# A change to a kernel

A Trainium2 kernel in raw Bass. Each change is traced through the code before it is run; then its result is given, and at the end why.

## The inputs

From the reference program:

~~~python
kernel_name = 'mk_macaron_d1_jaxref_r4_be4fd2'
~~~

The reference program's inputs, by name, type and shape:

~~~text
L0_attn_x: float32 [2, 4096, 256]
L0_attn_Wq: float32 [256, 256]
L0_attn_Wk: float32 [256, 256]
L0_attn_Wv: float32 [256, 256]
L0_attn_Wb: float32 [256, 4]
L0_attn_conv_q_w: float32 [256, 1, 4]
L0_attn_conv_k_w: float32 [256, 1, 4]
L0_attn_conv_v_w: float32 [256, 1, 4]
L0_attn_rms_w: float32 [64]
L0_attn_Wo: float32 [256, 256]
L0_ffn_gate_w: float32 [256, 8]
L0_ffn_w1: float32 [8, 256, 128]
L0_ffn_w2: float32 [8, 128, 256]
L0_ffn_w3: float32 [8, 256, 128]
~~~

## The kernel

This version passes the check below. Parts that the changes do not touch are left out, as marked.

~~~python
from contextlib import ExitStack
import concourse.bass as bass
from concourse import mybir
P = 128
B, L, DM = 2, 4096, 256
NT = B * L // P
KC = DM // P
E, HF = 8, 128
TPB = 4
TB = TPB * P
H, D, KW = 4, 64, 4
PR = H // 2
NB = NT // TPB
GB = 8
# ... lines 15 to 29 left out
def wait(eng, sem, value):
    if not (isinstance(value, int) and value <= 0):
        eng.wait_ge(sem, value)
# ... lines 33 to 66 left out
def ffn(nc, name, src, xrows, sums, others_of, kept, fresh, first_stage):
    ctx = ExitStack()
    with ctx:
# ... lines 70 to 80 left out
        before = sb("before", [P, P])
        ones = sb("ones", [P, P])
# ... lines 83 to 110 left out
        upto8 = sb("upto8", [P, 2, 2 * GB, E])
        choice = picked[:, :, GB:]
# ... lines 113 to 115 left out
        row = sb("row", [P, 2, GB, E])
# ... lines 117 to 149 left out
        both = pt("both", [P, 2, KC, TB])
# ... lines 151 to 174 left out
        PICK, ROWS = 11, 5
# ... lines 176 to 187 left out
        def table_row(k, which, engine, most):
            _, got = nc.values_load_multi_w_load_instructions(
                tab[0:1, which, TPB * k:TPB * (k + 1)], engines=[engine], min_val=0, max_val=most,
                skip_runtime_bounds_check_because="the table holds sums of at most seven ones, and rows of the lists")
# ... lines 192 to 245 left out
        def _(pe):
# ... lines 247 to 255 left out
            def logits(m, h):
# ... lines 257 to 259 left out
                for j in range(TPB):
                    c = (TPB * h + j) * E
                    for q in range(KC):
                        last = pe.matmul(lg[:, c:c + E], xT[:, h, q, j * P:(j + 1) * P], gws[:, q, :],
                                         start=(h == 0 and j == 0 and q == 0), stop=(q == KC - 1),
                                         skip_group_check=True)
                last.then_inc(lg_done, 1)
            def positions(m):
                pe.wait_ge(consts, CONSTS)
                pe.wait_ge(mask_ready, m + 1)
                wait(pe, row_part, ROWS * m)
                pe.matmul(pos[:, 0:2 * GB * E], before[:], choice.rearrange("p r j e -> p r (j e)"),
                          start=True, stop=False, skip_group_check=True)
                pe.matmul(pos[:, 0:2 * GB * E], ones[:],
                          upto8[:, :, GB - 1:2 * GB - 1].rearrange("p r j e -> p r (j e)"),
                          start=False, stop=True, skip_group_check=True)
                pe.matmul(pos[:, 2 * GB * E:2 * (GB + 1) * E], ones[:], upto8[:, :, 2 * GB - 1, :],
                          start=False, stop=True, skip_group_check=True).then_inc(pos_done, 1)
# ... lines 278 to 287 left out
            def up(k, experts):
# ... lines 289 to 292 left out
                for j in range(TPB):
                    for t, (a, b) in enumerate(TERMS):
                        for q in range(KC):
                            last = pe.matmul(hp[:, j, :], (xhi, xlo)[b][:, k % 2, q, j * P:(j + 1) * P],
                                             ws[:, bass.ds(experts[j], 1), a, q].rearrange("p o d -> p (o d)"),
                                             start=(j % 2 == 0 and t == 0 and q == 0), stop=(t == 2 and q == KC - 1),
                                             skip_group_check=True)
# ... lines 300 to 309 left out
            def down(k, experts):
# ... lines 311 to 313 left out
                for j in range(TPB):
                    for t, (a, b) in enumerate(TERMS):
                        last = pe.matmul(yb[:, j, :], (hhi, hlo)[b][:, k % 2, j * P:(j + 1) * P],
                                         ws[:, bass.ds(experts[j], 1), a, 2].rearrange("p o d -> p (o d)"),
                                         start=(j % 2 == 0 and t == 0), stop=(t == 2), skip_group_check=True)
                last.then_inc(down_done, 1)
            if first_stage:
# ... lines 321 to 326 left out
                for m in range(NG):
# ... lines 328 to 330 left out
                    positions(m)
# ... lines 332 to 351 left out
        def _(dve):
# ... lines 353 to 372 left out
            def choose(m):
                n = PICK * m
# ... lines 375 to 386 left out
                dve.tensor_tensor(choice[:, 0], first[:], over(rank1[:]), ALU.is_equal).then_inc(pick, 1)
                dve.wait_ge(pick, n + 3)
                dve.scalar_tensor_tensor(others[:], choice[:, 0], -3.0e38, lsub[:, :, 0:E], ALU.mult, ALU.add)\
# ... lines 390 to 399 left out
                dve.tensor_tensor(choice[:, 1], ranked[:], over(rank2[:]), ALU.is_equal).then_inc(pick, 1)
                dve.wait_ge(pick, n + 9)
                dve.tensor_tensor(upto2[:, :, GB:], choice, picked[:, :, GB - 1:2 * GB - 1], ALU.add).then_inc(pick, 1)
# ... lines 403 to 406 left out
                dve.tensor_tensor(upto8[:, :, GB:], upto4[:, :, GB:], upto4[:, :, GB - 4:2 * GB - 4], ALU.add)\
# ... lines 408 to 424 left out
            def places(m):
                n = ROWS * m
                dve.wait_ge(pos_done, m + 1)
                dve.tensor_tensor(row[:], pos[:, 0:2 * GB * E].rearrange("p (r j e) -> p r j e", r=2, e=E),
# ... lines 429 to 433 left out
                dve.tensor_tensor(chosen[:], choice, row[:], ALU.mult).then_inc(row_part, 1)
# ... lines 435 to 439 left out
            def tile_table():
                end = nextrow[:, NG % 2] if first_stage else kept.ends[:]
                if first_stage:
                    dve.wait_ge(row_part, ROWS * NG)
# ... lines 444 to 508 left out
            if first_stage:
# ... lines 510 to 512 left out
                for buf in (picked, upto2, upto4, upto8):
# ... lines 514 to 554 left out
        def _(act):
# ... lines 556 to 559 left out
            def exps(m):
                act.wait_ge(pick, PICK * m + 5)
# ... lines 562 to 568 left out
            def scaled(k):
# ... lines 570 to 574 left out
                for j in range(TPB):
                    row = xin[:, k % 5, j]
                    last = act.activation(xs[:, k % 2, j], row[:, 0:DM], ACT.Identity, scale=row[:, c:c + 1],
                                          bias=row[:, c + 1:c + 2])
# ... lines 579 to 632 left out
        def _(pool):
# ... lines 634 to 639 left out
            def scatter(m):
                pool.wait_ge(row_part, ROWS * (m + 1))
# ... lines 642 to 649 left out
            def put(k):
                pool.wait_ge(to_ready, k + 1)
                wait_results(pool, k + 1)
                adds = k >= NSP and others_of is None
# ... lines 654 to 662 left out
            if first_stage:
# ... lines 664 to 669 left out
                pool.memset(before[:], 1.0).then_inc(consts, 1)
                pool.wait_ge(consts, 1)
                pool.affine_select(out=before[:], in_=before[:], compare_op=ALU.is_ge, fill=0.0, base=-1,
                                   pattern=[[1, P]], channel_multiplier=-1).then_inc(consts, 1)
                pool.memset(ones[:], 1.0).then_inc(consts, 1)
# ... lines 675 to 699 left out
def attention(nc, name, src, others_of, mid_x, dst, xrows, n_dram, i_dram, r_dram, kept, fresh):
    ctx = ExitStack()
    NS = L // P
# ... lines 703 to 706 left out
    with ctx:
# ... lines 708 to 777 left out
        before = sb("before", [P, P])
        ones = sb("ones", [P, P])
# ... lines 780 to 802 left out
        upto8 = sb("upto8", [P, 2, 2 * GB, E])
        choice = picked[:, :, GB:]
        lsum = sb("lsum", [P, GB])
        scl = sb("scl", [P, 2, GB])
        row = sb("row", [P, 2, GB, E])
# ... lines 808 to 815 left out
        sc = pt("sc", [P, 2, 512])
# ... lines 817 to 844 left out
        (gT_done, gT_ready, glg_done, glg_read, gstats_part, gmv_ready, gvar_ready, grstd_ready, gnorm_part, gpick,
         gmask_ready, gexp_ready, gscl_part, gscl_ready, gpos_done, grow_part, grow_made, xg_loaded, gscattered) = (
            sem(n) for n in ("gT_done", "gT_ready", "glg_done", "glg_read", "gstats_part", "gmv_ready", "gvar_ready",
                             "grstd_ready", "gnorm_part", "gpick", "gmask_ready", "gexp_ready", "gscl_part",
                             "gscl_ready", "gpos_done", "grow_part", "grow_made", "xg_loaded", "gscattered"))
# ... lines 850 to 856 left out
        SOLVE = 2 * SB - 2
        R16 = 16 * 6
        ZEROED = 10
        NORM, PICK, ROWS = 4, 13, 5
        def after(f):
            m, par, turn = f
            return m + 1, (par + 1) % 4, turn + par % 2
        def steps_of(eng, body):
            def go(i, c, f, g, t, s, u, v):
                body(*(((4 * i + c + d), (c + d) % 4, 2 * i + (c + d) // 2) if on else None
                       for d, on in ((3, f), (2, g), (1, t), (0, s), (-1, u))),
                     ((i - 1 if c > 0 else i - 2), c) if v else None)
            for c in range(1, 4):
                go(-1, c, True, c > 1, c > 2, False, False, False)
            for i in range(2):
                for c in range(4):
                    go(i, c, True, True, True, True, i + c > 0, i > 0 and c > 0)
            with eng.Fori(2, NS // 4 - 1) as i:
                for c in range(4):
                    go(i, c, True, True, True, True, True, True)
# ... lines 877 to 883 stand in the diff
                wait(sp, sem, value)
                pass_by(sp, passed)
            def store_x(f):
                m, par, _ = f
                hold(x_ready, m + 1)
                sp.dma_start(mid_v[m], xin[:, par]).then_inc(x_stored, 16)
            def load_residual(st):
                m, par, _ = st
                hold(stored, 16 * (m - 1))
                hold(gT_done, m - 1)
                hold(gmv_ready, m - 1)
                hold(x_stored, 16 * (m + 1))
                sp.dma_start(xres[:, par % 2], mid_v[m]).then_inc(res_loaded, 16)
            def store_result(st):
                m, par, _ = st
                hold(y_read, m + 1)
                sp.dma_start(o_v[m], xres[:, par % 2]).then_inc(stored, 16)
            def load_batch(v):
                n = v[0]
                hold(stored, 64 * (n + 1))
# ... lines 904 to 936 left out
            def body(f, g, t, s, u, v):
                more = f and not (isinstance(f[0], int) and f[0] + 1 >= NS)
# ... lines 939 to 955 left out
            hold(stored, 16 * NS)
            hold(gscattered, 16 * 2 * NT)
        @block.tensor
        def _(pe):
# ... lines 960 to 968 left out
            def project(out, w, col, start):
                for k, (a, b) in enumerate(TERMS):
                    for q in range(KC):
                        last = pe.matmul(out, w[:, a, q, col], (xhi, xlo)[b][:, q, :], skip_group_check=True,
# ... lines 973 to 1013 left out
            def gram(g, q):
# ... lines 1015 to 1017 left out
                for s in range(2):
# ... lines 1019 to 1021 left out
                    for h in range(2):
                        last = pe.matmul(tp[:, s, h * 2 * P:(h + 1) * 2 * P], kx[:, q, s, h, :],
                                         kq[:, par, q, s], start=(h == 0), stop=True, skip_group_check=True)
                    last.then_inc(gram_done[s], 1)
            def first_products16(t):
                m, par, _ = t
                pe.wait_ge(r16_ready, R16 * (m + 1))
                for s in range(2):
                    pe.wait_ge(gram_read[s], min(PR * (m + 2), PR * NS) if isinstance(m, int) else PR * (m + 2))
                pe.wait_ge(n16_ready, m + 1)
                for i in range(4):
                    last = pe.matmul(tp[:, 0, i * P:(i + 1) * P], n16[:, i], r16b[:, i],
                                     start=(i == 0), stop=True, skip_group_check=True)
                last.then_inc(x16_done, 1)
            def second_products16(t):
                m, par, _ = t
                pe.wait_ge(x16_ready, m + 1)
                for i in range(4):
                    last = pe.matmul(tp[:, 1, 0:P], i16[:, i], x16[:, i], start=(i == 0), stop=(i == 3),
                                     skip_group_check=True)
                last.then_inc(u16_done, 1)
            def first_products32(t):
# ... lines 1044 to 1054 left out
                for s in range(2):
                    for j in range(2):
                        last = pe.matmul(tp[:, 0, (2 * s + j) * P:(2 * s + j + 1) * P],
                                         n32[:, s, j], r32b[:, j, s],
                                         start=(s == 0 and j == 0), stop=True, skip_group_check=True)
                last.then_inc(x32_done, 1)
            def second_products32(t):
# ... lines 1062 to 1064 left out
                for s in range(2):
                    for j in range(2):
                        last = pe.matmul(tp[:, 0, s * P:(s + 1) * P], i32[:, s, j], x32[:, s, j],
                                         start=(s == 0 and j == 0), stop=(j == 1), skip_group_check=True)
                last.then_inc(u32_done, 1)
            def first_products64(t):
# ... lines 1071 to 1074 left out
                for s in range(2):
                    for h in range(H):
                        pe.transpose(tp[0:64, s, h * 64:(h + 1) * 64], tu[0:64, s, h, 0:64], ident[0:64, 0:64])
                    for h in range(H):
                        last = pe.matmul(tp[0:64, s, 2 * P + h * 64:2 * P + (h + 1) * 64],
                                         nn[:, par % 2, s, h, 0:64], tu[:, s, h, P // 2:],
                                         start=(h == 0), stop=True, skip_group_check=True)
                    last.then_inc(tx_done[s], 1)
            def second_products64(t):
                m, par, _ = t
                for s in range(2):
                    pe.wait_ge(tx_ready[s], m + 1)
                    pass_by(pe, passed)
                    for h in range(H):
                        last = pe.matmul(tp[0:64, s, h * 64:(h + 1) * 64], tt[0:64, s, h], x64[0:64, s, h],
                                         start=(h == 0), stop=True, skip_group_check=True)
                    last.then_inc(u64_done[s], 1)
            def column_sums():
                pe.wait_ge(g_set, 3)
                pe.wait_ge(g_loaded, 16)
                for q in range(KC):
                    last = pe.matmul(sc[:, 1, 0:E], ones[:], gws[:, q, :], start=(q == 0), stop=(q == KC - 1),
                                     skip_group_check=True)
                last.then_inc(colsum_done, 1)
            def gate_turn(u):
                m, par, _ = u
                pe.wait_ge(y_read, m + 1)
                for s in range(2):
                    pe.wait_ge(s_ready[s], m + 3 if not isinstance(m, int) else min(m + 3, NS + 1))
                pass_by(pe, passed)
                for q in range(KC):
                    for s in range(2):
                        last = pe.transpose(sc[:, 0, (2 * q + s) * P:(2 * q + s + 1) * P],
                                            xres[:, par % 2, s, q * P:(q + 1) * P], ident[:])
                last.then_inc(gT_done, 1)
            def gate_products(u):
                m = u[0]
                pe.wait_ge(gT_ready, m + 1)
                wait(pe, glg_read, m)
                for s in range(2):
                    for q in range(KC):
# ... lines 1116 to 1129 stand in the diff
            def state_in(st, v):
# ... lines 1131 to 1141 stand in the diff
                    last.then_inc(ks_done[s], 1)
            def out_in(st):
                m, par, _ = st
                wait(pe, y_read, m)
                for s in range(2):
                    for r in range(PR):
                        pe.matmul(ob[:, s * DM + r * P:s * DM + (r + 1) * P], kq[:, par, r, s, 1, :],
                                  state[:, s, r, :], start=(s == 0 and r == 0), stop=False, skip_group_check=True)
            def mids(st):
                m, par, _ = st
                for s in range(2):
                    pe.wait_ge(r_ready[s], m + 1)
                    pe.wait_ge(tc_ready[s], m + 1)
                    for h in range(H):
                        r = h // 2
                        last = pe.matmul(sc[:, s, h * P:(h + 1) * P], tc[:, s, h, :], vn[:, par, s, r * P:(r + 1) * P],
                                         start=(h == 0), stop=True, skip_group_check=True)
                    last.then_inc(mid_done[s], 1)
            def state_out(st):
                m, par, _ = st
                for s in range(2):
                    pe.wait_ge(mid_ready[s], m + 1)
                    mm = mid[:, s].rearrange("p h (g d) -> p (h g) d", d=D)
                    for r in range(PR):
                        last = pe.matmul(sc[:, s, r * P:(r + 1) * P], ktok[:, par, s, r * P:(r + 1) * P],
                                         mm[:, 4 * r:4 * r + 4:3, :], start=(r == 0), stop=True,
                                         skip_group_check=True)
                    last.then_inc(ds_done[s], 1)
            def outputs(st):
                m, par, _ = st
                for s in range(2):
                    pe.wait_ge(mid_ready[s], m + 1)
                    for h in range(H):
                        r = h // 2
                        last = pe.matmul(ob[:, s * DM + r * P:s * DM + (r + 1) * P], at[:, par, s, h, :],
                                         mid[:, s, h, :], start=False, stop=(h % 2 == 1), skip_group_check=True)
# ... lines 1178 to 1186 left out
            def out_project(st):
# ... lines 1188 to 1190 left out
                for s in range(2):
                    for k, (a, b) in enumerate(TERMS):
                        for r in range(PR):
                            last = pe.matmul(ob[:, s * DM:(s + 1) * DM], (othi, otlo)[b][:, r, s, :], wos[:, a, r, :],
                                             start=(s == 0 and k == 0 and r == 0), stop=(k == 2 and r == PR - 1),
                                             skip_group_check=True)
                last.then_inc(y_done, 1)
            def body(f, g, t, s, u, v):
                if s:
                    state_in(s, v)
                if g:
                    if isinstance(g[0], int) and g[0] == 0:
# ... lines 1203 to 1217 left out
                    qkv(f, 0)
                    beta_rows(f)
                if t:
                    second_products16(t)
                if f:
                    qkv(f, 1)
                if t:
                    first_products32(t)
                if s:
                    out_turn(s)
                if f:
                    qkv(f, 2)
                if t:
                    second_products32(t)
                if f:
                    beta_turn(f)
                if s:
                    state_out(s)
                if t:
# ... lines 1237 to 1251 stand in the diff
        @block.vector
        def _(dve):
            def norm_stats(f):
                m, par, turn = f
                dve.wait_ge(x_ready, m + 1)
                wait(dve, xn_ready, m)
                for s in range(2):
                    dve.bn_stats(stats[:, s, :], xin[:, par, s, :]).then_inc(stats_part, 1)
                dve.wait_ge(stats_part, 2 * (m + 1))
                pass_by(dve, passed)
                for s in range(2):
                    last = dve.bn_aggr(mv[:, s, :], stats[:, s, :])
                last.then_inc(stats_ready, 1)
            def norm_in(f):
                m, par, turn = f
                dve.wait_ge(rstd_ready, m + 1)
                wait(dve, xT_done, m)
                for s in range(2):
                    last = dve.tensor_scalar(xn[:, s, :], xin[:, par, s, :], mv[:, s, 0:1], rstd[:, s:s + 1],
                                             ALU.subtract, ALU.mult)
                last.then_inc(xn_ready, 1)
            def x_low(f):
                m = f[0]
                dve.wait_ge(xhi_ready, m + 1)
                dve.tensor_tensor(xlo[:].rearrange("p c t -> p (c t)"), fr[:, 0, :],
                                  xhi[:].rearrange("p c t -> p (c t)").bitcast(F32), ALU.subtract).then_inc(xlo_ready, 1)
# ... lines 1278 to 1370 left out
            def remainder(st):
                m, par, _ = st
                for s in range(2):
                    dve.wait_ge(ks_done[s], m + 1)
                    dve.wait_ge(vn_ready, m + 1)
                    dve.tensor_tensor(vn[:, par, s, :], vn[:, par, s, :], sc[:, s, 0:DM], ALU.subtract)\
                       .then_inc(r_ready[s], 1)
            def state_add(st):
                m = st[0]
                for s in range(2):
                    dve.wait_ge(ds_done[s], m + 1)
                    d = sc[:, s, 0:DM].rearrange("p (r c) -> p r c", c=P)
# ... lines 1383 to 1401 left out
                m = st[0]
                dve.wait_ge(othi_ready, m + 1)
                dve.tensor_tensor(otlo[:].rearrange("p r s t -> p (r s t)"), ob[:],
                                  othi[:].rearrange("p r s t -> p (r s t)").bitcast(F32), ALU.subtract)\
                   .then_inc(otlo_ready, 1)
            def residual(st):
                m, par, _ = st
                dve.wait_ge(y_done, m + 1)
                dve.wait_ge(res_loaded, 16 * (m + 1))
                x = xres[:, par % 2].rearrange("p s d -> p (s d)")
                dve.tensor_tensor(x, ob[:], x, ALU.add).then_inc(y_read, 1)
            def gate_stats(u):
                m, par, _ = u
                dve.wait_ge(y_read, m + 1)
                pass_by(dve, passed)
                for s in range(2):
                    dve.bn_stats(gstats[:, s, :], xres[:, par % 2, s, :]).then_inc(gstats_part, 1)
                dve.wait_ge(gstats_part, 2 * (m + 1))
                pass_by(dve, passed)
                for s in range(2):
                    last = dve.bn_aggr(gmv[:, par, s, :], gstats[:, s, :])
                last.then_inc(gmv_ready, 1)
            def gate_products_out(u):
                m, par, _ = u
                dve.wait_ge(glg_done, m + 1)
                dve.tensor_copy(glg[:, 2 * par:2 * par + 2].rearrange("p j e -> p (j e)"), sc[:, 1, 0:2 * E])\
                   .then_inc(glg_read, 1)
            def over(t):
                return t.unsqueeze(2).broadcast_to([P, GB, E])
            def of_tiles(t):
                return t.unsqueeze(1).broadcast_to([P, GB, E])
            def gate_norm(v):
                n = v[0]
                if isinstance(n, int) and n == 0:
                    dve.wait_ge(g_set, 6)
                    dve.wait_ge(colsum_ready, 1)
                    dve.wait_ge(zeroed, 1 + ZEROED)
                dve.wait_ge(grstd_ready, n + 1)
                pass_by(dve, passed)
                dve.tensor_tensor(gshift[:].rearrange("p (c s) -> p c s", s=2), gmv[:, :, :, 0],
                                  grstd[:].rearrange("p (c s) -> p c s", s=2), ALU.mult).then_inc(gnorm_part, 1)
                dve.wait_ge(glg_read, 4 * (n + 1))
                dve.tensor_tensor(gscaled[:], glg[:], over(grstd[:]), ALU.mult).then_inc(gnorm_part, 1)
                dve.wait_ge(gnorm_part, NORM * n + 1)
# ... lines 1446 to 1452 stand in the diff
                dve.tensor_reduce(lmax[:], gnormed[:], AX.X, ALU.max).then_inc(gpick, 1)
                dve.wait_ge(gpick, k + 1)
                wait(dve, gexp_ready, n)
                dve.tensor_tensor(lsub[:, :, 0:E], gnormed[:], over(lmax[:]), ALU.subtract).then_inc(gpick, 1)
                dve.wait_ge(gpick, k + 2)
                dve.scalar_tensor_tensor(first[:], lsub[:, :, 0:E], 0.0, of_tiles(rank[:]), ALU.is_ge, ALU.mult)\
                   .then_inc(gpick, 1)
                dve.wait_ge(gpick, k + 3)
                dve.tensor_reduce(rank1[:], first[:], AX.X, ALU.max).then_inc(gpick, 1)
# ... lines 1462 to 1467 stand in the diff
                dve.wait_ge(gpick, k + 6)
                dve.tensor_reduce(lsub[:, :, E], others[:], AX.X, ALU.max).then_inc(gpick, 1)
                dve.wait_ge(gpick, k + 7)
                dve.tensor_tensor(second[:], others[:], over(lsub[:, :, E]), ALU.is_equal).then_inc(gpick, 1)
                dve.wait_ge(gpick, k + 8)
                dve.tensor_tensor(ranked[:], second[:], of_tiles(rank[:]), ALU.mult).then_inc(gpick, 1)
                dve.wait_ge(gpick, k + 9)
# ... lines 1475 to 1480 stand in the diff
                dve.tensor_tensor(upto4[:, :, GB:], upto2[:, :, GB:], upto2[:, :, GB - 2:2 * GB - 2], ALU.add)\
                   .then_inc(gpick, 1)
                dve.wait_ge(gpick, k + 13)
                dve.tensor_tensor(upto8[:, :, GB:], upto4[:, :, GB:], upto4[:, :, GB - 4:2 * GB - 4], ALU.add)\
                   .then_inc(gmask_ready, 1)
            def gate_scores(v):
                n = v[0]
                dve.wait_ge(gexp_ready, n + 1)
                dve.tensor_reduce(lsum[:], lexp[:, :, 0:E], AX.X, ALU.add).then_inc(gscl_part, 1)
                dve.wait_ge(gscl_part, 2 * n + 1)
                dve.reciprocal(scl[:, 0], lsum[:]).then_inc(gscl_part, 1)
                dve.wait_ge(gscl_part, 2 * n + 2)
                dve.tensor_tensor(scl[:, 1], lexp[:, :, E], scl[:, 0], ALU.mult).then_inc(gscl_ready, 1)
            def gate_row_ends(v):
                n = v[0]
                factors, addends = (xg[:, :, DM + 1 + k:DM + 5:2] for k in range(2))
                scores = scl[:].rearrange("p r j -> p j r")
                wait(dve, gscattered, 16 * 2 * GB * n)
                pass_by(dve, passed)
                dve.tensor_scalar(xg[:, :, DM], xg[:, :, DM], 4.0 * P, None, ALU.add).then_inc(grow_made, 1)
                dve.wait_ge(gscl_ready, n + 1)
                dve.tensor_tensor(factors, scores, grstd[:].unsqueeze(2).broadcast_to([P, GB, 2]), ALU.mult)\
                   .then_inc(grow_made, 1)
                dve.scalar_tensor_tensor(addends, scores, -1.0, gshift[:].unsqueeze(2).broadcast_to([P, GB, 2]),
# ... lines 1505 to 1514 stand in the diff
                   .then_inc(grow_part, 1)
                dve.wait_ge(grow_part, ROWS * n + 2)
                dve.tensor_tensor(chosen[:], choice, row[:], ALU.mult).then_inc(grow_part, 1)
                dve.wait_ge(grow_part, ROWS * n + 3)
                dve.tensor_reduce(slot[:], chosen[:], AX.X, ALU.add).then_inc(grow_part, 1)
                dve.wait_ge(grow_part, ROWS * n + 4)
                wait(dve, gscattered, 16 * 2 * GB * n)
                dve.tensor_copy(slots[:], slot[:]).then_inc(grow_part, 1)
            def column_sums_out():
                dve.wait_ge(colsum_done, 1)
                dve.tensor_copy(colsum[:], sc[:, 1, 0:E]).then_inc(colsum_ready, 1)
            def clear_buffers():
                for s in range(2):
                    dve.memset(state[:, s], 0.0).then_inc(s_ready[s], 1)
                for buf in (mid, r16b, i16, i32, tu, r32b):
                    dve.memset(buf[:], 0.0).then_inc(zeroed, 1)
                for buf in (picked, upto2, upto4, upto8):
                    dve.memset(buf[:, :, 0:GB], 0.0).then_inc(zeroed, 1)
            def add_experts(f):
                m, par, turn = f
                dve.wait_ge(x_loaded[par % 2], 32 * (turn + 1))
                wait(dve, x_ready, m)
                pass_by(dve, passed)
                dve.tensor_tensor(xin[:, par], xin[:, par], yin[:, par % 2], ALU.add).then_inc(x_ready, 1)
            add_experts((0, 0, 0))
            norm_stats((0, 0, 0))
            norm_in((0, 0, 0))
            dve.memset(raw[:], 0.0).then_inc(zeroed, 1)
            dve.wait_ge(zeroed, 1)
            def body(f, g, t, s, u, v):
                more = f and not (isinstance(f[0], int) and f[0] + 1 >= NS)
                if g:
                    if isinstance(g[0], int) and g[0] == 0:
                        dve.wait_ge(masks, 1)
                    gram_out(g, 0)
                if f:
                    history(f)
                if s:
# ... lines 1553 to 1565 stand in the diff
                    add_experts(after(f))
                if t:
                    first_out16(t)
                if more:
                    norm_stats(after(f))
                if t:
                    second_out16(t)
                if s:
                    out_scale(s)
                if f:
                    conv(f, 0, 1)
                    conv(f, 0, 2, 3)
                if t:
                    first_out32(t)
                if f:
                    conv(f, 1, 1, 2)
                if t:
                    second_out32(t)
                if s:
                    out_low(s)
                if f:
                    conv(f, 1, 3)
                if s:
                    state_add(s)
                if f:
                    if isinstance(f[0], int) and f[0] == 0:
                        clear_buffers()
                    betas(f)
                    conv(f, 2, 1, 2)
                    conv(f, 2, 3)
                if s:
# ... lines 1597 to 1612 stand in the diff
            steps_of(dve, body)
        @block.scalar
        def _(act):
            def load_x(f):
                m, par, _ = f
                wait(act, x_stored, 16 * (m - 3))
                wait(act, x_ready, m - 1)
                pass_by(act, passed)
                act.dma_start(xin[:, par], x_v[m]).then_inc(x_loaded[par % 2], 16)
                act.dma_start(yin[:, par % 2], y_v[m]).then_inc(x_loaded[par % 2], 16)
            def x_high(f):
                m = f[0]
                act.wait_ge(xT_done, m + 1)
                wait(act, qkv_done, 3 * m)
                act.activation(xhi[:].rearrange("p c t -> p (c t)"), fr[:, 0, :], ACT.Copy).then_inc(xhi_ready, 1)
            def raw_out(f, j):
                m = f[0]
                act.wait_ge(qkv_done, 3 * m + j + 1)
                act.wait_ge(hist_ready, m + 1)
                act.activation(raw[:, j].rearrange("p r s t -> p (r s) t")[:, :, KW - 1:],
# ... lines 1633 to 1714 left out
            def mid_out(st):
                m = st[0]
                for s in range(2):
                    act.wait_ge(mid_done[s], m + 1)
                    mm = mid[:, s].rearrange("p h (g d) -> p (h g) d", d=D).rearrange("p (r g) d -> p r g d", r=PR)
                    pp = sc[:, s, :].rearrange("p (r g d) -> p r g d", r=PR, d=D)
# ... lines 1721 to 1731 left out
            def gate_turned(u):
                m = u[0]
                act.wait_ge(gT_done, m + 1)
                wait(act, glg_done, m)
                act.activation(gT[:].rearrange("p c t -> p (c t)"), sc[:, 0, :], ACT.Copy).then_inc(gT_ready, 1)
            def gate_exps(v):
                n = v[0]
                act.wait_ge(gpick, PICK * n + 7)
# ... lines 1740 to 1742 left out
            def body(f, g, t, s, u, v):
                more = f and not (isinstance(f[0], int) and f[0] + 1 >= NS)
# ... lines 1745 to 1756 left out
                    first_rows(t)
                if f:
                    beta_tanh(f)
                    tap0(f, 0)
                if t:
                    rows32(t)
                if f:
                    raw_out(f, 1)
                if t:
                    inverses32(t)
                if f:
                    tap0(f, 1)
                    raw_out(f, 2)
                    tap0(f, 2)
                if s:
                    out_high(s)
                if t:
                    first_out64(t)
                if f:
# ... lines 1776 to 1787 stand in the diff
            count = [0]
            def link(ins):
                count[0] += 1
                ins.then_inc(mask_step, 1)
                pool.wait_ge(mask_step, count[0])
            def select(view, pattern, base, mult, op=ALU.is_ge, fill=0.0):
                link(pool.affine_select(out=view, in_=view, compare_op=op, fill=fill, base=base, pattern=pattern,
                                        channel_multiplier=mult))
            def inverse_std(m):
                pool.wait_ge(stats_ready, m + 1)
                wait(pool, xn_ready, m)
                pass_by(pool, passed)
                pool.tensor_scalar(var_eps[:], mv[:, :, 1], EPS, None, ALU.add).then_inc(rstd_part, 1)
                pool.wait_ge(rstd_part, m + 1)
                pool.tensor_tensor(rstd[:], var_eps[:], powers[:, 1, 0:2], ALU.pow).then_inc(rstd_ready, 1)
            def gate_pow(v):
                n = v[0]
                pool.wait_ge(gmv_ready, 4 * (n + 1))
                wait(pool, grow_made, 3 * n)
# ... lines 1807 to 1811 left out
            def gate_scatter(v, rows):
                n = v[0]
                pool.wait_ge(grow_part, ROWS * (n + 1))
                pool.wait_ge(grow_made, 3 * (n + 1))
                pool.wait_ge(xg_loaded, 32 * (n + 1))
                pass_by(pool, passed)
                for k in rows:
                    r, j = k // GB, k % GB
                    pool.indirect_dma_start(
                        out=xrows, out_offset=bass.IndirectOffsetOnAxis(ap=slots[:, r, j:j + 1], axis=0),
                        in_=xg[:, j, :], in_offset=None).then_inc(gscattered, 16)
# ... lines 1823 to 1844 left out
            pool.memset(ones[:], 1.0).then_inc(g_set, 1)
            pool.memset(before[:], 1.0).then_inc(g_set, 1)
            pool.wait_ge(g_set, 2)
            pool.affine_select(out=before[:], in_=before[:], compare_op=ALU.is_ge, fill=0.0, base=-1,
# ... lines 1849 to 1896 left out
                pool.tensor_scalar(ovar[:], oms[:], 1.0 / D, None, ALU.mult).then_inc(ovar_part, 1)
                pool.tensor_scalar(oeps[:], ss[:, par, :, 1, :], D * EPS, None, ALU.mult).then_inc(ovar_part, 1)
                pool.wait_ge(ovar_part, 2 * m + 2)
                pool.tensor_tensor(osum[:], ovar[:], oeps[:], ALU.add).then_inc(osum_ready, 1)
                pool.wait_ge(osum_ready, m + 1)
                wait(pool, on_ready, m)
                pool.tensor_tensor(og[:], osum[:], powers[:, 1, :].rearrange("p (s h) -> p s h", s=2),
                                   ALU.pow).then_inc(og_ready, 1)
            def body(f, g, t, s, u, v):
                more = f and not (isinstance(f[0], int) and f[0] + 1 >= NS)
                if v and v[1] == 1:
                    gate_pow(v)
                if s:
                    out_factor(s)
                if more:
                    inverse_std(f[0] + 1)
                if g:
                    invert_blocks(g, 1, SB // 2 - 2)
                    invert_blocks(g, SB // 2 - 2, SB - 1)
                if f:
# ... lines 1917 to 1925 stand in the diff
        return nc.dram_tensor(n, shape, F32, kind="Internal").ap()
    first_sums, second_results = dram("first_sums", [B * L, DM]), dram("second_results", [B * L, DM])
    x1, x2 = dram("x_after_first", [B * L, DM]), dram("x_after_attention", [B * L, DM])
    xrows = dram("rows_in", [NROWS, ROW])
    n_dram, i_dram = dram("small_blocks", [8, 8, 16, 16]), dram("small_inverses", [8, 8, 16, 16])
    r_dram = dram("small_inverses_turned", [16, 8, 8, 16])
    fresh = Fresh(wq, wk, wv, wb, cq, ck, cv, rms_w, wo, gate_w, w1, w2, w3)
    flat_x, flat_out = x.rearrange("b l d -> (b l) d"), out.rearrange("b l d -> (b l) d")
    with ExitStack() as ctx:
        kept = Kept(ctx, nc)
        ffn(nc, "ffn1", flat_x, xrows, first_sums, second_results, kept, fresh, True)
        kept.clear_semaphores()
        attention(nc, "attn", first_sums, second_results, x1, x2, xrows, n_dram, i_dram, r_dram, kept, fresh)
        kept.clear_semaphores()
        ffn(nc, "ffn2", x2, xrows, flat_out, None, kept, fresh, False)
_INS = ["L0_attn_x", "L0_attn_Wq", "L0_attn_Wk", "L0_attn_Wv", "L0_attn_Wb", "L0_attn_conv_q_w", "L0_attn_conv_k_w",
        "L0_attn_conv_v_w", "L0_attn_rms_w", "L0_attn_Wo", "L0_ffn_gate_w", "L0_ffn_w1", "L0_ffn_w2", "L0_ffn_w3"]
_OUTS = [((B, L, DM), "float32")]
def kernel(**inputs):
# ... lines 1945 to 1960 left out
~~~

## The check

Each version is built for the chip and then run in the instruction-level simulator with its race detector on. The run must end, and the outputs must be finite and agree with the reference within bounds. A version can fail by a data race, a semaphore race, a deadlock, NaN or inf, wrong values, a read of memory that it has not written, or a refusal by the build. The simulator fills memory that was never written with NaN and refuses most reads of bytes that still belong to an earlier tile.

## Change 1, to the kernel above

~~~diff
--- before.py
+++ after.py
@@ -877,7 +877,8 @@
             for c in range(4):
                 go(NS // 4 - 1, c, c < 1, c < 2, c < 3, True, True, True)
             go(NS // 4, 0, False, False, False, False, True, True)
-            go(NS // 4, 1, False, False, False, False, False, True)
+            for c in range(1, 3):
+                go(NS // 4, c, False, False, False, False, False, True)
         @block.sync
         def _(sp):
             def hold(sem, value):
@@ -1116,14 +1117,13 @@
                         last = pe.matmul(sc[:, 1, s * E:(s + 1) * E], gT[:, q, s * P:(s + 1) * P], gws[:, q, :],
                                          start=(s == 0 and q == 0), stop=(q == KC - 1), skip_group_check=True)
                 last.then_inc(glg_done, 1)
-            def positions(v):
+            def positions(v, u):
                 n = v[0]
                 pe.wait_ge(gmask_ready, n + 1)
-                wait(pe, glg_read, 4 * (n + 1) + 1 if not isinstance(n, int) else min(4 * (n + 1) + 1, NS))
-                a, b = 2 * GB * E, 2 * (GB + 1) * E
-                pe.matmul(sc[:, 1, 0:a], before[:], choice.rearrange("p r j e -> p r (j e)"),
-                          start=True, stop=False, skip_group_check=True)
-                pe.matmul(sc[:, 1, 0:a], ones[:], upto8[:, :, GB - 1:2 * GB - 1].rearrange("p r j e -> p r (j e)"),
+                a, b = 2 * E + 2 * GB * E, 2 * E + 2 * (GB + 1) * E
+                pe.matmul(sc[:, 1, 2 * E:a], before[:], choice.rearrange("p r j e -> p r (j e)"),
+                          start=u is None, stop=False, skip_group_check=True)
+                pe.matmul(sc[:, 1, 2 * E:a], ones[:], upto8[:, :, GB - 1:2 * GB - 1].rearrange("p r j e -> p r (j e)"),
                           start=False, stop=True, skip_group_check=True)
                 pe.matmul(sc[:, 1, a:b], ones[:], upto8[:, :, 2 * GB - 1, :],
                           start=False, stop=True, skip_group_check=True).then_inc(gpos_done, 1)
@@ -1131,11 +1131,12 @@
                 m, par, _ = st
                 if isinstance(m, int) and m == 0:
                     pe.wait_ge(colsum_ready, 1)
-                wait(pe, glg_read, m - 1)
-                if v and v[1] == 2:
-                    pe.wait_ge(grow_part, ROWS * v[0] + 2)
                 for s in range(2):
                     pe.wait_ge(s_ready[s], m + 1)
+                    if s == 1:
+                        wait(pe, glg_read, m - 1)
+                        if v and v[1] == 3:
+                            pe.wait_ge(grow_part, ROWS * v[0] + 2)
                     for r in range(PR):
                         last = pe.matmul(sc[:, s, r * P:(r + 1) * P], kq[:, par, r, s, 0, :], state[:, s, r, :],
                                          start=(r == 0), stop=True, skip_group_check=True)
@@ -1237,15 +1238,16 @@
                     first_products64(t)
                 if s:
                     out_project(s)
+                if u:
+                    gate_turn(u)
                 if f:
                     turn_back(f)
                 if t:
                     second_products64(t)
                 if u:
-                    gate_turn(u)
                     gate_products(u)
-                if v and v[1] == 1:
-                    positions(v)
+                if v and v[1] == 2:
+                    positions(v, u)
                 if t and isinstance(t[0], int) and t[0] == 0:
                     column_sums()
             steps_of(pe, body)
@@ -1446,7 +1448,7 @@
                 dve.tensor_tensor(gcorr[:], over(gshift[:]), of_tiles(colsum[:]), ALU.mult).then_inc(gnorm_part, 1)
                 dve.wait_ge(gnorm_part, NORM * n + 3)
                 dve.tensor_tensor(gnormed[:], gscaled[:], gcorr[:], ALU.subtract).then_inc(gnorm_part, 1)
-            def gate_choose(v):
+            def gate_first(v):
                 n = v[0]
                 k = PICK * n
                 dve.wait_ge(gnorm_part, NORM * (n + 1))
@@ -1462,6 +1464,9 @@
                 dve.wait_ge(gpick, k + 4)
                 wait(dve, gpos_done, n)
                 dve.tensor_tensor(choice[:, 0], first[:], over(rank1[:]), ALU.is_equal).then_inc(gpick, 1)
+            def gate_second(v):
+                n = v[0]
+                k = PICK * n
                 dve.wait_ge(gpick, k + 5)
                 dve.scalar_tensor_tensor(others[:], choice[:, 0], -3.0e38, lsub[:, :, 0:E], ALU.mult, ALU.add)\
                    .then_inc(gpick, 1)
@@ -1475,6 +1480,9 @@
                 dve.tensor_reduce(rank2[:], ranked[:], AX.X, ALU.max).then_inc(gpick, 1)
                 dve.wait_ge(gpick, k + 10)
                 dve.tensor_tensor(choice[:, 1], ranked[:], over(rank2[:]), ALU.is_equal).then_inc(gpick, 1)
+            def gate_sums(v):
+                n = v[0]
+                k = PICK * n
                 dve.wait_ge(gpick, k + 11)
                 dve.tensor_tensor(upto2[:, :, GB:], choice, picked[:, :, GB - 1:2 * GB - 1], ALU.add).then_inc(gpick, 1)
                 dve.wait_ge(gpick, k + 12)
@@ -1505,10 +1513,10 @@
                                          ALU.mult, ALU.mult).then_inc(grow_made, 1)
             def gate_places(v):
                 n = v[0]
-                a, b = 2 * GB * E, 2 * (GB + 1) * E
+                a, b = 2 * E + 2 * GB * E, 2 * E + 2 * (GB + 1) * E
                 dve.wait_ge(gpos_done, n + 1)
                 wait(dve, grow_part, ROWS * n)
-                dve.tensor_tensor(row[:], sc[:, 1, 0:a].rearrange("p (r j e) -> p r j e", r=2, e=E),
+                dve.tensor_tensor(row[:], sc[:, 1, 2 * E:a].rearrange("p (r j e) -> p r j e", r=2, e=E),
                                   kept.ends[:].unsqueeze(2).broadcast_to([P, 2, GB, E]), ALU.add).then_inc(grow_part, 1)
                 dve.wait_ge(grow_part, ROWS * n + 1)
                 dve.tensor_tensor(kept.ends[:], kept.ends[:], sc[:, 1, a:b].rearrange("p (r e) -> p r e", r=2), ALU.add)\
@@ -1553,13 +1561,15 @@
                     remainder(s)
                 if g:
                     gram_out(g, 1)
+                if f:
+                    x_low(f)
                 if v and v[1] == 1:
                     gate_norm(v)
-                    gate_choose(v)
+                    gate_first(v)
+                if v and v[1] == 2:
+                    gate_sums(v)
                 if u:
                     gate_stats(u)
-                if f:
-                    x_low(f)
                 if s:
                     out_norm(s)
                 if more:
@@ -1597,16 +1607,20 @@
                     residual(s)
                 if t:
                     scale_inverse(t)
+                if v and v[1] == 1:
+                    gate_second(v)
+                if t:
                     second_out64(t)
                 if more:
                     norm_in(after(f))
+                if v and v[1] == 2:
+                    gate_scores(v)
+                    gate_row_ends(v)
                 if f:
                     norms(f)
                 if u:
                     gate_products_out(u)
-                if v and v[1] == 1:
-                    gate_scores(v)
-                    gate_row_ends(v)
+                if v and v[1] == 2:
                     gate_places(v)
                 if t and isinstance(t[0], int) and t[0] == 0:
                     column_sums_out()
@@ -1776,12 +1790,13 @@
                     silus(f, 0)
                     silus(f, 1)
                     silus(f, 2)
+                if u:
+                    gate_turned(u)
+                if f:
                     lone_keys(f)
                     squares(f)
                 if v and v[1] == 1:
                     gate_exps(v)
-                if u:
-                    gate_turned(u)
             steps_of(act, body)
         @block.gpsimd
         def _(pool):
@@ -1917,9 +1932,8 @@
                     key_norms(f)
                     values(f)
                 if v and v[1] != 1:
-                    gate_scatter(v, {2: range(6), 3: range(6, 11), 0: range(11, 16)}[v[1]])
-                elif v and isinstance(v[0], int) and v[0] == NS // 4 - 1:
-                    gate_scatter(v, range(16))
+                    last = isinstance(v[0], int) and v[0] == NS // 4 - 1
+                    gate_scatter(v, range(16) if last else {2: range(4), 3: range(4, 10), 0: range(10, 16)}[v[1]])
             steps_of(pool, body)
 def build(nc, x, wq, wk, wv, wb, cq, ck, cv, rms_w, wo, gate_w, w1, w2, w3, out):
     def dram(n, shape):
~~~

### Trace

1. The diff, in order.
- `steps_of`: the tail `go(NS // 4, 1, ...)` becomes c = 1 and 2 with only `v` set.
- PE `positions(v, u)`: drops the `glg_read` wait, moves its output from columns 0 on to columns 2E on of `sc[:, 1]`, and uses `start=u is None`.
- `state_in`: the `glg_read` and `grow_part` waits apply only before s = 1. The `grow_part` wait moves from phase 2 to phase 3.
- PE body: `gate_turn` goes before `turn_back`; `positions` moves from phase 1 to phase 2.
- DVE: `gate_choose` splits into `gate_first`, `gate_second`, `gate_sums`; `gate_places` reads the shifted columns. `x_low` moves earlier; scores, row ends and places run in phase 2.
- ACT: `gate_turned` goes before `lone_keys`.
- Pool: scatter ranges become 4, 6, 6, and all 16 at phase 2 for the last batch.

2. Trips. NS = 32, and step (i, c) has s = 4i+c, u = 4i+c-1, v = (i-1, c) for c > 0 or (i-2, 0). First batch: (1,1), (1,2), (1,3), (2,0), all n = 0. Middle, n = 3: (4,1), (4,2), (4,3), (5,0). Last, n = 7: (8,1), (8,2), both with u None. The scatter gives range(4), range(4,10), range(10,16), which is 16. Batch 7 gets range(16) at (8,2). The final `hold(gscattered, 16 * 2 * NT)` needs 1024 = 8·16·8 for NT = 64; 8 batches × 16 DMAs × 16 = 2048 = 16·2·64. That corrects the first figure, and the count agrees.

3. Does splitting the choice break its semaphore counts? `gate_first` supplies gpick k+1 to k+5 in phase 1, `gate_second` supplies the following ones up to the write of `choice[:, 1]`, and `gate_sums` waits k+11 in phase 2. The sequence of operations is the old one. `gate_exps` needs `PICK * n + 7`, given by `gate_second` in the same phase. ACT reaches it at the end of its body, and DVE needs `gexp_ready` n+1 only in phase 2. No cycle follows.

4. Are buffers overwritten early? `gate_first` waits `gpos_done` n before writing `choice[:, 0]`, which also covers `choice[:, 1]` and upto8 written later on the same queue. At phase 1, `gate_norm` still reads `gmv` and `glg` before `gate_stats(u)` and `gate_products_out(u)` replace slot 0. `gshift` is read at phase 2 and next written at phase 1 of the next batch. `gate_pow` waits `grow_made` 3n before replacing `grstd`. The row ends wait for `gscattered` 256n, issued through phase 0 of the same i. Closed by those waits.

5. Could the moved turns deadlock? `gate_turn(u)` waits `y_read` m+1 from the previous step and `s_ready[s]` m+3, which is `state_add` of tile m+1, the current s. DVE issues that before `residual` and `gate_second`. ACT runs `gate_turned` before `lone_keys`, while PE runs `gate_turn` before `turn_back`, so PE does not need `lone_keys` first. `x_low` waits `xhi_ready`; the ACT call of `x_high` is left out, and no printed wait ties it to `gate_norm`. No cycle is visible.

6. Can `state_in` overwrite bank data early? Bank 0 last held the turned xres. PE waited `gT_ready` in `gate_products`, so ACT has read it. Bank 1, s = 1: `glg_read` m-1 covers u = m-2, the previous step. At phase 3, `grow_part` 5n+2 covers both reads of the positions by `gate_places`. At (8,2) no later `state_in` exists. Closed.

7. Are the accumulate bits right? At (2,2), u = 9 and n = 1. `gate_products` has `start=(s == 0 and q == 0)` on `sc[:, 1, 0:E]`, which clears the bits of the whole bank on all four quadrants. The later matmuls set only columns 0 to 15. `positions` uses columns 16 to 143 with start False: the first matmul overwrites, the second adds, and the third overwrites columns 144 to 159. The Trainium skill (PSUM) describes exactly this rule for two groups in one bank with disjoint columns. At (8,2), u is None, so start True clears the bank, and columns 144 to 159 then overwrite. The tile-31 products were read, since `gate_norm` for n = 7 waited `glg_read` 32 before gmask 8. Values are right.

8. What orders `positions` against the DVE read of bank 1 at phase 2? Take (2,2), u = 9, n = 1:
- PE: `gate_products(u)` ends with `last.then_inc(glg_done, 1)`, reaching 10. Next on the queue, `positions` waits only `pe.wait_ge(gmask_ready, n + 1)`, here 2.
- DVE: `gate_sums` raises `gmask_ready` to 2 early in the same body, before `gate_stats`. Much later, `gate_products_out` waits `glg_done` 10 and reads `sc[:, 1, 0:2 * E]`, then raises `glg_read` to 10.

The removed line `wait(pe, glg_read, 4 * (n + 1) + 1 ...)` was what held `positions` behind the read of its step's tile. Now the three matmuls may write columns 16 to 159 while DVE reads columns 0 to 15.

9. Does the column shift excuse that? The bytes are disjoint, so the values of a byte-wise race are safe. But `sc` is `[P, 2, 512]` in F32, so `sc[:, 1]` is one 2 KiB bank, and both accesses cover the same partitions. The Trainium skill (PSUM) says a TensorE write with a VectorE read in the same bank and quadrant at once raises PSUM_COLLISION, disjoint columns included, and that guarding must be by bank.

10. Does another wait order the two? In phase 2 DVE reaches `gate_places` and its `gpos_done` wait only after `gate_products_out`, so the read does not wait for `positions`. In the other direction, `gmask_ready` comes before the read in DVE program order and gives nothing. `glg_read` is next waited by PE in the next step's `state_in`, after `positions`. The pair is unordered for n = 0 to 6, first at (1,2) with u = 5. Whether it overlaps in time depends on how late DVE arrives after `norms(f)`: DVE waiting at `glg_done` overlaps, and a late DVE finds PE finished.

11. Weighing. The loop tail, counts, accumulate bits, buffer reuse and queue order close. The one fault is the bank-1 access pair of `positions` and `gate_products_out`, possible on some schedules rather than forced on all, with clean bytes. A detector that judges banks by ordering would report it at the first batch; one that judges bytes, or only actual overlap, could let it through. The forecast is a PSUM bank conflict, with real doubt.

Verdict before the run: it fails with a data race (chance of passing: 42 in 100).

### Result

The version failed with a data race.

~~~text
PsumBankConflict: PSUM bank conflict (core 0): DVE READ(attn_sc) and the earlier PE WRITE(attn_sc) both use PSUM bank 6, partitions 0-31, and nothing orders them: the earlier instruction is PE instruction #3377 and engine DVE is only synchronized with PE instructions through #3374.
Prior Instruction I-15000 :  PE Matmult out=[dt.float32@attn_sc_set+656:[[1024, 128], [1, 16]]] in=[dt.float32@attn_upto8_set+120:[[256, 128], [128, 2], [1, 8]], dt.float32@attn_ones_set:[[128, 128], [1, 128]]] start_tensor_calc=False stop_tensor_calc=True tile_size=(128, 128) tile_position=(0, 0)  update:S[attn_gpos_done]++1
Current Instruction I-18143 : DVE TensorCopy wait:S[attn_glg_done]>=6 out=[dt.float32@attn_glg_set+16:[[64, 128], [1, 16]]] in=[dt.float32@attn_sc_set+512:[[1024, 128], [1, 16]]]  update:S[attn_glg_read]++1
~~~

## Trying a fix

Step 8 found this fault. DVE's copy waiting for attn_glg_done at 6 is `gate_products_out` for tile 5, at (1,2). PE #3377 is the third matmul of `positions`, writing at +656, column 144; #3374 ends `gate_products`. The removed `glg_read` wait must return, counted for phase 2.

~~~diff
--- before.py
+++ after.py
@@ -1121,4 +1121,5 @@
                 n = v[0]
                 pe.wait_ge(gmask_ready, n + 1)
+                wait(pe, glg_read, u[0] + 1 if u else NS)
                 a, b = 2 * E + 2 * GB * E, 2 * E + 2 * (GB + 1) * E
                 pe.matmul(sc[:, 1, 2 * E:a], before[:], choice.rearrange("p r j e -> p r (j e)"),
~~~

PE now starts the bank-1 group after DVE has copied tile u, and `gpos_done` still guards the later read. At (i,2) the count is 4i+2; at (8,2) it is 32, already reached. DVE copies before waiting for `gpos_done`, and `gate_products` precedes the wait on PE, so no printed cycle appears. Left-out lines around `x_low` and the scatters could still hide a second fault; the counts favour a pass. Chance of passing: 85 in 100.

The patched version passed the check.

The run confirms that the added wait orders the pair, with no new race, deadlock or wrong value; the patched version was not run on a chip. It cures the fault and gives up only the freedom of `positions`, and of the PE matmuls queued behind it, to start before that copy. "must return" is too strong: any order between the two accesses would do. That #3374 "ends `gate_products`" is likely, since the message does not print that instruction.

## Why change 1 failed

The deciding rule is that TensorE writes and VectorE reads of one bank and quadrant need an order, whatever the columns. It comes from the Trainium skill (PSUM).

In the passing kernel, the removed wait held the matmuls, then in phase 1, behind the copy of their own step's tile. Its old count, left unchanged in phase 2, would have been one too low.

A chip can be harmed too when the accesses overlap: the skill gives an error and wrong data in colliding reads (not run).

The trace in hindsight. The forecast was right. Step 10 decided it: no wait orders `positions` and `gate_products_out` either way, and it named the first pair that the message reports. Step 8 rightly named the removed `glg_read` wait, and the patched version passed with that order restored for phase 2.

Step 2 first wrote "needs 1024 = 8·16·8 for NT = 64"; the true figure is 16·2·64 = 2048, as the step itself then corrects.

Step 11 doubted whether the detector judges banks or bytes and ordering or overlap; the message's "nothing orders them", on disjoint columns, settles that. Steps 4 and 5 rest partly on left-out lines, among them the rest of `gate_pow`, the ACT call of `x_high` and the waits of `turn_back`.

To carry over. When a change moves matmuls into another step and drops their wait on a reader of the same PSUM bank, check that semaphores still order them, one way or the other, against every access of another engine to that bank and quadrant, even if the columns are now disjoint.
